# A change to a kernel

A Trainium2 kernel in raw Bass. Each change is traced through the code before it is run; then its result is given, and at the end why.

## The inputs

From the reference program:

~~~python
kernel_name = 'mk_rec_standalone_d1_rec_r8_21c91a'
~~~

The reference program's inputs, by name, type and shape:

~~~text
r_dense: float32 [512, 13]
r_sparse_idx: int32 [512, 26]
L0_rec_emb_tables: float32 [26, 12500, 64]
L0_rec_dw1: float32 [13, 64]
L0_rec_db1: float32 [64]
L0_rec_dw2: float32 [64, 64]
L0_rec_db2: float32 [64]
L0_rec_ow1: float32 [2079, 512]
L0_rec_ob1: float32 [512]
L0_rec_ow2: float32 [512, 256]
L0_rec_ob2: float32 [256]
L0_rec_ow3: float32 [256, 128]
L0_rec_ob3: float32 [128]
L0_rec_ow4: float32 [128, 1]
L0_rec_ob4: float32 [1]
~~~

## The kernel

This version passes the check below.

~~~python
from contextlib import ExitStack
import concourse.bass as bass
from concourse import mybir
B = 512
NF = 26
V = 12500
D = 64
ND = 13
NE = NF + 1
H1, H2, H3 = 512, 256, 128
P = 128
TILES = B // P
LAST = TILES - 1
FIELD_CHUNKS = NF // 2
QUAD = 32
GROUPS = [(0, 4), (4, 8), (8, 12), (12, 13)]
NG = len(GROUPS)
SLOTS = 7
QUAD_SLOTS = [6, 6, 7, 7]
PLACES = 4 * SLOTS
DENSE_PLACE = SLOTS - 1
IDLE_PLACE = 2 * SLOTS - 1
EVEN_PLACE = 2 * SLOTS
ODD_PLACES = [0, 1, 2, 3, 7, 8, 9, 10, 4, 5, 11, 12, 27]
ONES_ROW = PLACES
CHUNKS = FIELD_CHUNKS + SLOTS
W_GROUP = 4
W_GROUPS = CHUNKS // W_GROUP
BANK_FROM = [0, 72, P]
EARLY = LAST * P
Z1_STEPS = [(0, 1), (1, 2), (2, 4)]
STEPS = len(Z1_STEPS)
K1 = H1 // P
LAYER2_STEPS = [[(0, 0)], [(0, 1), (1, 0), (1, 1)], [(0, 2), (0, 3), (1, 2), (1, 3)]]
DENSE_X, DENSE_W1, DENSE_W2, DENSE_B1, DENSE_B2 = 0, B, B + D, B + 2 * D, B + 2 * D + 1
DENSE_COLS = B + 2 * D + 2
IDENT, OW2, OW3 = 0, P, P + 4 * H2
OW4 = OW3 + 2 * H3
OB2, OB3, OB4 = OW4 + 1, OW4 + 3, OW4 + 4
SMALL_COLS = OW4 + 5
F32 = mybir.dt.float32
I32 = mybir.dt.int32
ACT = mybir.ActivationFunctionType
ALU = mybir.AluOpType
def place(field):
    return EVEN_PLACE + field // 2 if field % 2 == 0 else ODD_PLACES[field // 2]
def build(nc, idx, tables, dense_pack, small_pack, w1, out):
    with ExitStack() as ctx:
        def sb(name, shape, dt=F32):
            return ctx.enter_context(nc.sbuf_tensor(name, shape, dt))
        def ps(name, shape):
            return ctx.enter_context(nc.psum_tensor(name, shape, F32))
        def sem(name):
            return ctx.enter_context(nc.semaphore(name))
        idx_raw = sb("idx_raw", [P, TILES, NF], I32)
        idx_wrap = sb("idx_wrap", [P, TILES, NF], I32)
        idx_pos = sb("idx_pos", [P, TILES, NF], I32)
        table_base = sb("table_base", [P, TILES, NF], I32)
        rows = sb("rows", [P, TILES, NF], I32)
        gathered = sb("gathered", [P, NF, D])
        dense_sb = sb("dense_sb", [D, DENSE_COLS])
        small = sb("small", [P, SMALL_COLS])
        dense_h = sb("dense_h", [D, B])
        dense_emb = sb("dense_emb", [D, B])
        w = sb("w", [P, CHUNKS, H1])
        emb = sb("emb", [P, P, PLACES])
        pairs = sb("pairs", [P, SLOTS, P])
        z1 = sb("z1", [P, H1])
        z1t = sb("z1t", [P, K1, B])
        z2t = sb("z2t", [P, H2 // P, B])
        z3t = sb("z3t", [P, B])
        y = sb("y", [1, B])
        ident = small[:, IDENT:IDENT + P]
        ow2 = small[:, OW2:OW2 + 4 * H2].rearrange("p (k n) -> p k n", k=4)
        ow3 = small[:, OW3:OW3 + 2 * H3].rearrange("p (k n) -> p k n", k=2)
        ow4 = small[:, OW4:OW4 + 1]
        turned = [ps(f"turned{i}", [P, 512]) for i in range(2)]
        acc = ps("acc", [P, H1])
        inter = [ps(f"inter{i}", [P, 512]) for i in range(2)]
        bank_a, bank_b, bank_c = (ps(f"bank_{x}", [P, 512]) for x in "abc")
        dense_mm1, dense_mm2 = bank_a[0:D, :], bank_b[0:D, :]
        idx_in = sem("idx_in")
        later_idx_in = sem("later_idx_in")
        base_made = sem("base_made")
        idx_step = sem("idx_step")
        rows_ready = sem("rows_ready")
        rows_done = sem("rows_done")
        dense_in = sem("dense_in")
        small_in = sem("small_in")
        w_in = [sem(f"w_in{i}") for i in range(W_GROUPS)]
        dense_mm = sem("dense_mm")
        dense_act = sem("dense_act")
        ones_set = sem("ones_set")
        group_in = [sem(f"group_in{g}") for g in range(NG)]
        group_turned = sem("group_turned")
        kept_act = sem("kept_act")
        kept_dve = sem("kept_dve")
        dense_placed = sem("dense_placed")
        inter_done = sem("inter_done")
        moved_act = sem("moved_act")
        moved_dve = sem("moved_dve")
        acc_done = sem("acc_done")
        z1_done = sem("z1_done")
        z1_turn = sem("z1_turn")
        z1t_done = sem("z1t_done")
        z2_mm = sem("z2_mm")
        z2_act = sem("z2_act")
        z2_dve = sem("z2_dve")
        z3_mm = sem("z3_mm")
        z3_act = sem("z3_act")
        y_mm = sem("y_mm")
        y_done = sem("y_done")
        y_out = sem("y_out")
        block = ctx.enter_context(nc.Block())
        def evens(g):
            c0, c1 = GROUPS[g]
            return emb[:, :, EVEN_PLACE + c0:EVEN_PLACE + c1].rearrange("p b c -> p c b")
        def odds(g):
            c0, c1 = GROUPS[g]
            if g == 2:
                return emb[0:D, :, 0:2 * SLOTS].rearrange("p b (h s) -> p h s b", s=SLOTS)[:, :, 4:6, :]
            first = ODD_PLACES[c0]
            return emb[0:D, :, first:first + c1 - c0].rearrange("p b c -> p c b")
        def turned_odds(g):
            c0, c1 = GROUPS[g]
            bank = turned[g % 2][D:P, 0:(c1 - c0) * P]
            if g == 2:
                return bank.rearrange("p (h s b) -> p h s b", h=2, s=2)
            return bank.rearrange("p (c b) -> p c b", b=P)
        def turned_all(g):
            c0, c1 = GROUPS[g]
            return turned[g % 2][:, 0:(c1 - c0) * P].rearrange("p (c b) -> p c b", b=P)
        def move(copy, k, quads):
            b0, b1 = BANK_FROM[k:k + 2]
            for j in quads:
                for q in range(4):
                    top = QUAD_SLOTS[q]
                    src = inter[k][QUAD * j:QUAD * j + PLACES, 0:(b1 - b0) // 4 * PLACES] \
                        .rearrange("p (n g) -> p n g", g=PLACES)[:, :, SLOTS * q:SLOTS * q + top]
                    dst = pairs[QUAD * q:QUAD * q + PLACES, 0:top, b0:b1] \
                        .rearrange("p s (n j) -> p n s j", j=4)[:, :, :, j]
                    last = copy(dst, src)
            return last
        @block.sync
        def _(sp):
            sp.dma_start(idx_raw[:, 0:1, :], idx[:, 0:1, :]).then_inc(idx_in, 16)
            sp.dma_start(idx_raw[:, 1:TILES, :], idx[:, 1:TILES, :]).then_inc(later_idx_in, 16)
            for g in range(W_GROUPS):
                groups = slice(g * W_GROUP, (g + 1) * W_GROUP)
                sp.dma_start(w[:, groups, :], w1[:, groups, :]).then_inc(w_in[g], 16)
            sp.wait_ge(y_done, 2)
            sp.dma_start(out, y[:]).then_inc(y_out, 16)
            sp.wait_ge(y_out, 16)
        @block.gpsimd
        def _(pool):
            nc.gpsimd.iota(table_base[:], pattern=[[0, TILES], [V, NF]], base=0,
                           channel_multiplier=0).then_inc(base_made, 1)
            pool.wait_ge(rows_ready, 1)
            for t in range(TILES):
                if t == 1:
                    pool.wait_ge(rows_done, 1)
                if t:
                    pool.wait_ge(inter_done, 2 * t)
                for g, (c0, c1) in enumerate(GROUPS):
                    for s in range(2 * c0, 2 * c1):
                        pool.indirect_dma_start(
                            out=gathered[:, s, :], out_offset=None, in_=tables,
                            in_offset=bass.IndirectOffsetOnAxis(ap=rows[:, t, s:s + 1], axis=0),
                        ).then_inc(group_in[g], 16)
        @block.tensor
        def _(pe):
            pe.wait_ge(dense_in, 16)
            nc.tensor.matmul(dense_mm1, dense_sb[0:ND, DENSE_W1:DENSE_W1 + D],
                             dense_sb[0:ND, DENSE_X:DENSE_X + B], start=True, stop=True).then_inc(dense_mm, 1)
            pe.wait_ge(dense_act, 1)
            nc.tensor.matmul(dense_mm2, dense_sb[:, DENSE_W2:DENSE_W2 + D],
                             dense_h[:], start=True, stop=True).then_inc(dense_mm, 1)
            pe.wait_ge(small_in, 16)
            def turn(t, g):
                c0, c1 = GROUPS[g]
                pe.wait_ge(group_in[g], (t + 1) * 2 * (c1 - c0) * 16)
                for c in range(c0, c1):
                    mm = nc.tensor.transpose(turned[g % 2][:, (c - c0) * P:(c - c0 + 1) * P],
                                             gathered[:, 2 * c:2 * c + 2, :].rearrange("p f d -> p (f d)"), ident)
                mm.then_inc(group_turned, 1)
            def kept(t, g):
                pe.wait_ge(kept_dve if g % 2 else kept_act, t * 2 + g // 2 + 1)
            def field_products(t, g):
                kept(t, g)
                if t == 0:
                    pe.wait_ge(w_in[g], 16)
                for c in range(*GROUPS[g]):
                    nc.tensor.matmul(acc[:], emb[:, :, place(2 * c)], w[:, c, :], start=(c == 0), stop=False)
            def interactions(t):
                pe.wait_ge(dense_placed, t + 1)
                kept(t, 3)
                for k in range(2):
                    for b in range(BANK_FROM[k], BANK_FROM[k + 1]):
                        j, n = b % 4, (b - BANK_FROM[k]) // 4
                        mm = nc.tensor.matmul(inter[k][QUAD * j:QUAD * j + PLACES, n * PLACES:(n + 1) * PLACES],
                                              emb[0:D, b, :], emb[0:D, b, :], start=True, stop=True)
                    mm.then_inc(inter_done, 1)
            def pair_product(t):
                if t == 0:
                    pe.wait_ge(w_in[W_GROUPS - 1], 16)
                pe.wait_ge(moved_act, t + 1)
                pe.wait_ge(moved_dve, t + 1)
                for s in range(SLOTS):
                    mm = nc.tensor.matmul(acc[:], pairs[:, s, :], w[:, FIELD_CHUNKS + s, :],
                                          start=False, stop=(s == SLOTS - 1))
                mm.then_inc(acc_done, 1)
            def z1_to_features(t, steps, banks):
                for step, (k0, k1) in enumerate(steps):
                    pe.wait_ge(z1_done, t + step + 1)
                    for k in range(k0, k1):
                        mm = nc.tensor.transpose(banks[step][:, (k - k0) * P:(k - k0 + 1) * P],
                                                 z1[:, k * P:(k + 1) * P], ident)
                    mm.then_inc(z1_turn, 1)
            def layer2(samples, done, steps, banks):
                n = samples.stop - samples.start
                for step, products in enumerate(steps):
                    pe.wait_ge(z1t_done, done + step + 1)
                    for m, k in products:
                        mm = nc.tensor.matmul(banks[m][:, 0:n], ow2[:, k, m * P:(m + 1) * P],
                                              z1t[:, k, samples], start=(k == 0), stop=(k == K1 - 1))
                        if k == K1 - 1:
                            mm.then_inc(z2_mm, 1)
            def layer3(samples, half, bank):
                n = samples.stop - samples.start
                pe.wait_ge(z2_act, half + 1)
                nc.tensor.matmul(bank[:, 0:n], ow3[:, 0, :], z2t[:, 0, samples], start=True, stop=False)
                pe.wait_ge(z2_dve, half + 1)
                nc.tensor.matmul(bank[:, 0:n], ow3[:, 1, :], z2t[:, 1, samples], start=False, stop=True) \
                  .then_inc(z3_mm, 1)
            def layer4(samples, half, bank):
                n = samples.stop - samples.start
                pe.wait_ge(z3_act, half + 1)
                nc.tensor.matmul(bank[0:1, 0:n], ow4, z3t[:, samples], start=True, stop=True).then_inc(y_mm, 1)
            early, late = slice(0, EARLY), slice(EARLY, B)
            for t in range(TILES):
                turn(t, 0)
                if t == LAST:
                    layer2(early, LAST - 1, [[(m, k) for m in range(2) for k in range(K1)]], (bank_a, bank_b))
                field_products(t, 0)
                turn(t, 1)
                if t == LAST:
                    layer3(early, 0, bank_c)
                field_products(t, 1)
                turn(t, 2)
                if t == LAST:
                    layer4(early, 0, bank_a)
                field_products(t, 2)
                turn(t, 3)
                interactions(t)
                field_products(t, 3)
                pair_product(t)
                if t < LAST:
                    z1_to_features(t, [(0, K1)], [bank_c])
            z1_to_features(LAST, Z1_STEPS, (bank_a, bank_b, bank_c))
            layer2(late, LAST, LAYER2_STEPS, (bank_a, bank_b))
            layer3(late, 1, turned[0])
            layer4(late, 1, turned[1])
        @block.scalar
        def _(act):
            act.dma_start(dense_sb[:], dense_pack).then_inc(dense_in, 16)
            act.dma_start(small[:], small_pack).then_inc(small_in, 16)
            act.wait_ge(dense_in, 16)
            act.wait_ge(dense_mm, 1)
            nc.scalar.activation(dense_h[:], dense_mm1, ACT.Relu,
                                 bias=dense_sb[:, DENSE_B1:DENSE_B1 + 1]).then_inc(dense_act, 1)
            act.wait_ge(dense_mm, 2)
            nc.scalar.activation(dense_emb[:], dense_mm2, ACT.Relu,
                                 bias=dense_sb[:, DENSE_B2:DENSE_B2 + 1]).then_inc(dense_act, 1)
            act.wait_ge(small_in, 16)
            def keep(t, g):
                act.wait_ge(group_turned, t * NG + g + 1)
                nc.scalar.activation(evens(g), turned_all(g), ACT.Copy)
                nc.scalar.activation(odds(g), turned_odds(g), ACT.Copy).then_inc(kept_act, 1)
            def dense_place(t):
                tile = slice(t * P, (t + 1) * P)
                nc.scalar.activation(emb[0:D, :, DENSE_PLACE], dense_emb[:, tile], ACT.Copy)
                nc.scalar.activation(pairs[0:D, SLOTS - 1, :], dense_emb[:, tile], ACT.Copy).then_inc(dense_placed, 1)
            def moves(t):
                for k in range(2):
                    act.wait_ge(inter_done, t * 2 + k + 1)
                    last = move(lambda dst, src: nc.scalar.activation(dst, src, ACT.Copy), k, (0, 1))
                last.then_inc(moved_act, 1)
            def z1_relu(t, steps):
                act.wait_ge(acc_done, t + 1)
                for k0, k1 in steps:
                    nc.scalar.activation(z1[:, k0 * P:k1 * P], acc[:, k0 * P:k1 * P], ACT.Relu).then_inc(z1_done, 1)
            def z2_relu(samples, half, bank):
                act.wait_ge(z2_mm, half * 2 + 1)
                nc.scalar.activation(z2t[:, 0, samples], bank[:, 0:samples.stop - samples.start], ACT.Relu,
                                     bias=small[:, OB2:OB2 + 1]).then_inc(z2_act, 1)
            def z3_relu(samples, half, bank):
                act.wait_ge(z3_mm, half + 1)
                nc.scalar.activation(z3t[:, samples], bank[:, 0:samples.stop - samples.start], ACT.Relu,
                                     bias=small[:, OB3:OB3 + 1]).then_inc(z3_act, 1)
            early, late = slice(0, EARLY), slice(EARLY, B)
            act.wait_ge(ones_set, 2)
            act.wait_ge(dense_act, 2)
            dense_place(0)
            for t in range(TILES):
                keep(t, 0)
                if t == LAST:
                    z2_relu(early, 0, bank_a)
                keep(t, 2)
                if t == LAST:
                    z3_relu(early, 0, bank_c)
                moves(t)
                z1_relu(t, Z1_STEPS if t == LAST else [(0, K1)])
                if t < LAST:
                    dense_place(t + 1)
            z2_relu(late, 1, bank_a)
            z3_relu(late, 1, turned[0])
        @block.vector
        def _(dve):
            dve.wait_ge(idx_in, 16)
            def row_numbers(n, tiles, done):
                nc.vector.tensor_scalar(idx_wrap[:, tiles, :], idx_raw[:, tiles, :], 0, V, ALU.is_lt, ALU.mult) \
                  .then_inc(idx_step, 1)
                dve.wait_ge(idx_step, n + 1)
                nc.vector.scalar_tensor_tensor(idx_pos[:, tiles, :], idx_raw[:, tiles, :], -V,
                                               idx_wrap[:, tiles, :], ALU.max, ALU.add).then_inc(idx_step, 1)
                dve.wait_ge(idx_step, n + 2)
                dve.wait_ge(base_made, 1)
                nc.vector.scalar_tensor_tensor(rows[:, tiles, :], idx_pos[:, tiles, :], V - 1,
                                               table_base[:, tiles, :], ALU.min, ALU.add).then_inc(done, 1)
            row_numbers(0, slice(0, 1), rows_ready)
            dve.wait_ge(later_idx_in, 16)
            row_numbers(2, slice(1, TILES), rows_done)
            nc.vector.memset(pairs[:], 1.0).then_inc(ones_set, 1)
            nc.vector.memset(emb[:, :, IDLE_PLACE], 0.0).then_inc(ones_set, 1)
            dve.wait_ge(small_in, 16)
            def keep(t, g):
                dve.wait_ge(group_turned, t * NG + g + 1)
                nc.vector.tensor_copy(evens(g), turned_all(g))
                nc.vector.tensor_copy(odds(g), turned_odds(g)).then_inc(kept_dve, 1)
            def moves(t):
                for k in range(2):
                    dve.wait_ge(inter_done, t * 2 + k + 1)
                    last = move(nc.vector.tensor_copy, k, (2, 3))
                last.then_inc(moved_dve, 1)
            def z1_features(t, steps, banks):
                for step, (k0, k1) in enumerate(steps):
                    dve.wait_ge(z1_turn, t + step + 1)
                    nc.vector.tensor_copy(z1t[:, k0:k1, t * P:(t + 1) * P],
                                          banks[step][:, 0:(k1 - k0) * P].rearrange("p (k b) -> p k b", b=P)) \
                      .then_inc(z1t_done, 1)
            def z2_relu(samples, half, bank):
                dve.wait_ge(z2_mm, half * 2 + 2)
                nc.vector.tensor_scalar(z2t[:, 1, samples], bank[:, 0:samples.stop - samples.start],
                                        small[:, OB2 + 1:OB2 + 2], 0.0, ALU.add, ALU.max).then_inc(z2_dve, 1)
            def outputs(samples, half, bank):
                dve.wait_ge(y_mm, half + 1)
                nc.vector.tensor_scalar(y[:, samples], bank[0:1, 0:samples.stop - samples.start],
                                        small[0:1, OB4:OB4 + 1], None, ALU.add).then_inc(y_done, 1)
            early, late = slice(0, EARLY), slice(EARLY, B)
            for t in range(TILES):
                if t == LAST:
                    z2_relu(early, 0, bank_b)
                keep(t, 1)
                if t == LAST:
                    outputs(early, 0, bank_a)
                keep(t, 3)
                moves(t)
                if t < LAST:
                    z1_features(t, [(0, K1)], [bank_c])
            z1_features(LAST, Z1_STEPS, (bank_a, bank_b, bank_c))
            z2_relu(late, 1, bank_b)
            outputs(late, 1, turned[1])
def lay_out(inputs):
    import numpy as np
    def given(name):
        return np.asarray(inputs[name])
    ow1 = given("L0_rec_ow1")
    w1 = np.zeros((P, CHUNKS, H1), ow1.dtype)
    fields = ow1[D:NE * D].reshape(FIELD_CHUNKS, P, H1)
    w1[:, 0:FIELD_CHUNKS] = fields.transpose(1, 0, 2)
    places = [DENSE_PLACE, *(place(s) for s in range(NF))]
    for g in range(1, NE):
        q, slot = divmod(places[g], SLOTS)
        for f in range(g):
            pair = NE * D + f * NE - f * (f + 1) // 2 + g - f - 1
            w1[QUAD * q + places[f], FIELD_CHUNKS + slot] = ow1[pair]
    w1[0:D, CHUNKS - 1] = ow1[0:D]
    w1[ONES_ROW, FIELD_CHUNKS] = given("L0_rec_ob1")
    dense_pack = np.zeros((D, DENSE_COLS), ow1.dtype)
    dense_pack[0:ND, DENSE_X:DENSE_X + B] = given("r_dense").T
    dense_pack[0:ND, DENSE_W1:DENSE_W1 + D] = given("L0_rec_dw1")
    dense_pack[:, DENSE_W2:DENSE_W2 + D] = given("L0_rec_dw2")
    dense_pack[:, DENSE_B1] = given("L0_rec_db1")
    dense_pack[:, DENSE_B2] = given("L0_rec_db2")
    small = np.zeros((P, SMALL_COLS), ow1.dtype)
    small[:, IDENT:IDENT + P] = np.eye(P, dtype=ow1.dtype)
    small[:, OW2:OW2 + 4 * H2] = given("L0_rec_ow2").reshape(4, P, H2).transpose(1, 0, 2).reshape(P, -1)
    small[:, OW3:OW3 + 2 * H3] = given("L0_rec_ow3").reshape(2, P, H3).transpose(1, 0, 2).reshape(P, -1)
    small[:, OW4:OW4 + 1] = given("L0_rec_ow4")
    small[:, OB2:OB2 + 2] = given("L0_rec_ob2").reshape(2, P).T
    small[:, OB3] = given("L0_rec_ob3")
    small[0, OB4] = given("L0_rec_ob4")[0]
    idx = given("r_sparse_idx").reshape(TILES, P, NF).transpose(1, 0, 2)
    return {
        "idx": np.ascontiguousarray(idx),
        "tables": given("L0_rec_emb_tables").reshape(NF * V, D),
        "dense_pack": dense_pack,
        "small_pack": small,
        "w1": w1,
    }
def kernel(**inputs):
    import concourse.bacc as bacc
    from concourse.bass_utils import run_bass_kernel_spmd
    nc = bacc.Bacc("TRN2", target_bir_lowering=False, num_devices=1)
    arrays = lay_out(inputs)
    args = [nc.dram_tensor(name, a.shape, mybir.dt.from_np(a.dtype), kind="ExternalInput").ap()
            for name, a in arrays.items()]
    out = nc.dram_tensor("out", (1, B), F32, kind="ExternalOutput").ap()
    build(nc, *args, out)
    got = run_bass_kernel_spmd(nc, [arrays], core_ids=[0])
    return got.results[0]["out"].reshape(B, 1)
~~~

## The check

Each version is built for the chip and then run in the instruction-level simulator with its race detector on. The run must end, and the outputs must be finite and agree with the reference within bounds. A version can fail by a data race, a semaphore race, a deadlock, NaN or inf, wrong values, a read of memory that it has not written, or a refusal by the build. The simulator fills memory that was never written with NaN and refuses most reads of bytes that still belong to an earlier tile. The race detector takes semaphore waits and drains, with what follows from them, as order. Queue order serves between TensorE's matmuls and transposes, except in the row-tile case below; on another engine it does not order a compute instruction's write after an earlier compute instruction's read, whatever the distance. It also counts as data races, when nothing orders them, two engines on one PSUM bank and 32-partition quadrant, reads included; two matmuls from different row tiles of one tiling mode into one bank and quadrant; and two Pool instructions in which different Q7 cores both read or both write the same 16 partitions, the cores being counted from each operand's start partition. A wait on an engine's compute instruction covers its earlier compute instructions. Most reads of SBUF or PSUM bytes last written under another tensor's name are refused, padding included.

## Change 1, to the kernel above

~~~diff
--- before.py
+++ after.py
@@ -239,23 +239,21 @@
             early, late = slice(0, EARLY), slice(EARLY, B)
             for t in range(TILES):
                 turn(t, 0)
-                if t == LAST:
-                    layer2(early, LAST - 1, [[(m, k) for m in range(2) for k in range(K1)]], (bank_a, bank_b))
                 field_products(t, 0)
                 turn(t, 1)
-                if t == LAST:
-                    layer3(early, 0, bank_c)
-                field_products(t, 1)
                 turn(t, 2)
-                if t == LAST:
-                    layer4(early, 0, bank_a)
-                field_products(t, 2)
+                kept(t, 1)
                 turn(t, 3)
                 interactions(t)
-                field_products(t, 3)
+                for g in range(1, NG):
+                    field_products(t, g)
                 pair_product(t)
                 if t < LAST:
                     z1_to_features(t, [(0, K1)], [bank_c])
+                if t == LAST - 1:
+                    layer2(early, LAST - 1, [[(m, k) for m in range(2) for k in range(K1)]], (bank_a, bank_b))
+                    layer3(early, 0, bank_c)
+                    layer4(early, 0, bank_a)
             z1_to_features(LAST, Z1_STEPS, (bank_a, bank_b, bank_c))
             layer2(late, LAST, LAYER2_STEPS, (bank_a, bank_b))
             layer3(late, 1, turned[0])
@@ -303,15 +301,14 @@
             dense_place(0)
             for t in range(TILES):
                 keep(t, 0)
-                if t == LAST:
-                    z2_relu(early, 0, bank_a)
                 keep(t, 2)
-                if t == LAST:
-                    z3_relu(early, 0, bank_c)
                 moves(t)
                 z1_relu(t, Z1_STEPS if t == LAST else [(0, K1)])
                 if t < LAST:
                     dense_place(t + 1)
+                if t == LAST - 1:
+                    z2_relu(early, 0, bank_a)
+                    z3_relu(early, 0, bank_c)
             z2_relu(late, 1, bank_a)
             z3_relu(late, 1, turned[0])
         @block.vector
@@ -358,15 +355,14 @@
                                         small[0:1, OB4:OB4 + 1], None, ALU.add).then_inc(y_done, 1)
             early, late = slice(0, EARLY), slice(EARLY, B)
             for t in range(TILES):
-                if t == LAST:
-                    z2_relu(early, 0, bank_b)
                 keep(t, 1)
-                if t == LAST:
-                    outputs(early, 0, bank_a)
                 keep(t, 3)
                 moves(t)
                 if t < LAST:
                     z1_features(t, [(0, K1)], [bank_c])
+                if t == LAST - 1:
+                    z2_relu(early, 0, bank_b)
+                    outputs(early, 0, bank_a)
             z1_features(LAST, Z1_STEPS, (bank_a, bank_b, bank_c))
             z2_relu(late, 1, bank_b)
             outputs(late, 1, turned[1])
~~~

### Trace

1. The diff, in order.
- PE loop, upper part: the `t == LAST` calls of `layer2`, `layer3` and `layer4` leave (banks a, b, c). `field_products(t, 1)` and `field_products(t, 2)` leave their places, and a bare `kept(t, 1)` stands before `turn(t, 3)`.
- PE loop, middle: after `interactions(t)`, a loop runs `field_products(t, g)` for g = 1, 2, 3 (`emb`, `w`, `acc`).
- PE loop, end: at t = 2, after `z1_to_features`, `layer2`, `layer3` and `layer4` of the early samples run.
- ACT: the early `z2_relu` and `z3_relu` move to the end of t = 2.
- DVE: the early `z2_relu` and `outputs` move to the end of t = 2.

2. Waits that go with the removed blocks. `field_products(t, g)` opens with `kept(t, g)`, which is `pe.wait_ge(kept_dve if g % 2 else kept_act, t * 2 + g // 2 + 1)`. Before the change, PE waited ahead of `interactions(t)` for kept_act >= 2t+1 (g=0), kept_dve >= 2t+1 (g=1), kept_act >= 2t+2 (g=2), and then kept_dve >= 2t+2 (g=3) inside it. After the change the waits ahead of the first interaction matmul are kept_act >= 2t+1, kept_dve >= 2t+1, dense_placed >= t+1 and kept_dve >= 2t+2. The wait kept_act >= 2t+2 now comes only in `field_products(t, 2)`, after the interactions.

3. PSUM banks `turned`. `turn(t, 2)` writes turned[0], read by ACT's `keep(t, 0)`; `field_products(t, 0)` has waited kept_act >= 2t+1. `turn(t, 3)` writes turned[1], read by DVE's `keep(t, 1)`; the bare `kept(t, 1)` closes it. `turn(t+1, 0)` writes turned[0] after `field_products(t, 2)` waited kept_act >= 2t+2, and `turn(t+1, 1)` writes turned[1] after kept_dve >= 2t+2. These are ordered.

4. Does `interactions(t)` read bytes that group 2's keep writes? The operands are `emb[0:D, b, :]`, all 28 places for every b. ACT's `keep(t, 2)` writes `evens(2)`, places 14+8 to 14+11, that is 22 to 25, and `odds(2)`, places 4, 5, 11 and 12 on partitions 0..63. All eight places lie inside the operand. So the read needs kept_act >= 2t+2.

5. Does another chain supply that order? At t = 0:
- `dense_placed >= 1` is raised by `dense_place(0)`, which ACT issues before `keep(0, 0)`; it says nothing of `keep(0, 2)`.
- kept_act >= 1 is raised by the last activation of `keep(0, 0)`, the instructions before `keep(0, 2)`.
- kept_dve >= 2 is raised by DVE's `keep(0, 3)`, which waits only for group_turned >= 4. That semaphore is raised by PE's transposes, and DVE waits on no ACT semaphore anywhere.
- group_in[3] comes from Pool, which waits on rows_ready, rows_done and inter_done only.
No path leads from the completion of `keep(0, 2)` to PE's first interaction matmul. ACT and PE are separate engines that meet only through semaphores.

6. Could it be ordered the other way, write after read? `keep(t, 2)` waits group_turned >= 4t+3, raised by `turn(t, 2)`, before the interactions. ACT's first wait on inter_done is in `moves(t)`, after `keep(t, 2)`. So the pair is unordered in both directions.

7. Middle and last trips. At t = 2 PE holds kept_act >= 5 from g = 0, while `keep(2, 2)` raises 6; dense_placed >= 3 is raised at the end of ACT's t = 1. At t = 3 PE holds kept_act >= 7 and `keep(3, 2)` raises 8. The same gap exists on all four tiles. On tile 0 a late ACT would also let PE read never-written `emb` bytes. Yet group 3's gathers take time after group 2's turn, so ACT probably finishes first in simulated time; the missing order remains regardless.

8. Does the moved early head deadlock? At t = 2, DVE's `z1_features(2)` makes z1t_done 3; `layer2(early, LAST - 1, ...)` waits for 3. It raises z2_mm to 2. ACT waits z2_mm >= 1 and DVE z2_mm >= 2. `layer3` waits z2_act >= 1 and z2_dve >= 1, `layer4` waits z3_act >= 1, and `outputs` waits y_mm >= 1. ACT reaches its early calls after `dense_place(3)`, which needs nothing later. No cycle.

9. Banks of the early head. `layer3` writes bank_c after z1t_done >= 3, so DVE's copy from it is over. `layer4` writes bank_a after z2_act >= 1 was waited. For the last tile, bank_b was freed by z2_dve >= 1 and bank_c by z3_act >= 1. bank_a is read by `outputs(early, ...)`, which precedes DVE's `moves(3)`; `pair_product(3)` waits moved_dve >= 4 before `z1_to_features(LAST, ...)` rewrites bank_a. Ordered.

10. `acc`, `inter` and `w`. `field_products(t, 0)` still starts `acc` with start=True at c = 0, and the later products accumulate with start=False; other matmuls between them use other banks. ACT's read of `acc` for tile t-1 precedes `keep(t, 0)`, so kept_act >= 2t+1 covers it. `inter` was freed by the moved_act and moved_dve waits of the preceding `pair_product`. On tile 0 each g waits w_in[g], g = 3 covering chunk 12. These add no fault.

11. Weighing. The deciding fault is the read of `emb` places 4, 5, 11, 12 and 22..25 by `interactions(t)` against ACT's writes in `keep(t, 2)`, with kept_act >= 2t+2 waited only afterwards. It is unordered on every schedule, starting at tile 0. An unwritten read or wrong values would need an unfavourable timing and rank lower. The forecast is a data race on `emb` between TensorE and ScalarE.

Verdict before the run: it fails with a data race (chance of passing: 3 in 100).

### Result

The version failed with a data race.

~~~text
RaceCondition: Single-core race (core 0)
READ(emb) without proper synchronization with prior op WRITE(emb) which is Activation instruction #9, but this READ is only synchronized with Activation instructions through #8.
Prior Instruction I-1162 : ACT Activation wait:S[group_turned]>=3 out=[dt.float32@emb_set+22:[[3584, 128], [1, 4], [28, 128]]] in=[dt.float32@turned0_set:[[512, 128], [1, 512]], 0, 1, 0] func=ActivationFunctionType.Copy 
Current Instruction I-415 :  PE Matmult wait:S[kept_dve]>=2 out=[dt.float32@inter0_set:[[512, 28], [1, 28]]] in=[dt.float32@emb_set:[[3584, 64], [1, 28]], dt.float32@emb_set:[[3584, 64], [1, 28]]] start_tensor_calc=True stop_tensor_calc=True tile_size=(64, 32) tile_position=(0, 0) 
~~~

## Trying a fix

Step 4 found this fault and step 5 its missing path. The prior op, `emb` from place 22 after `group_turned>=3`, is the `evens(2)` write of `keep(0, 2)`; the current Matmult with `kept_dve>=2` is the first product of `interactions(0)`. `kept(t, 2)` must precede it.

~~~diff
--- before.py
+++ after.py
@@ -245,4 +245,5 @@
                 kept(t, 1)
                 turn(t, 3)
+                kept(t, 2)
                 interactions(t)
                 for g in range(1, NG):
~~~

The added wait, kept_act >= 2t+2, counts the last activation of `keep(t, 2)` and so covers both its writes before any interaction reads `emb`. ACT needs only group_turned >= 4t+3 for them, already raised by `turn(t, 2)`, so no cycle arises. The repeated wait in `field_products(t, 2)` is harmless. The remaining risk is a fault in the moved early head that the first one hid; its bank and semaphore chains recount as ordered. Chance of passing: 95 in 100.

The patched version passed the check.

The pass confirms that the missing wait was the fault and that the moved early head raises no second one in the simulator; the patched version was not run on a chip. The patch cures the race. It gives up the overlap of `keep(t, 2)` with the interactions, and the order of the change stays. The forecast's "needs only" leaves out ACT's earlier waits in its queue; none depends on `interactions(t)`.

## Why change 1 failed

The rule comes from the check: a read on one engine of bytes that another engine wrote needs an order made by semaphore waits or drains, or by what follows from them. The Trainium skill's architecture overview agrees: engines run independently, and unsynchronised access to the same memory is a real hazard. Before the change, the wait in `field_products(t, 2)` stood ahead of `interactions(t)` and protected it as a side effect. A chip could multiply unwritten `emb` bytes on tile 0 and the previous tile's values later (not run).

The trace in hindsight. The forecast was right, and by the reported cause. Steps 2, 4 and 5 hold and decided it. Step 5's "DVE waits on no ACT semaphore anywhere" leaves aside `small_in`, which a DMA issued by ACT raises; ACT issues that DMA before any `keep`, so it gives no order after `keep(0, 2)`.

Step 7's "ACT probably finishes first in simulated time" is a guess about timing. The failure does not settle it, because the detector judges order. The patched version keeps the moved early head and its banks unaltered, so its pass supports steps 8 to 10 in the simulator. Step 7's unwritten read on tile 0 has the same cause, and the added `kept(t, 2)` removes it.

To carry over. When a helper that opens with a wait is moved behind another consumer, list every byte that consumer reads, and check that each write is still ordered before it: for a compute instruction's write, by a wait on a semaphore that the write or a later compute instruction of its engine raises, by a chain of waits that leads back to such an increment, or by a drain with what follows from it.
